# A change to a kernel

A Trainium2 kernel in raw Bass. Each change is traced through the code before it is run; then its result is given, and at the end why.

## The inputs

From the reference program:

~~~python
kernel_name = 'mk_adaln_d1_jaxref_r4_68db62'
~~~

The reference program's inputs, by name, type and shape:

~~~text
L0_attn_x: float32 [8, 512, 256]
L0_attn_wq: float32 [256, 256]
L0_attn_wk: float32 [256, 256]
L0_attn_wv: float32 [256, 256]
L0_attn_wgq: float32 [256, 128]
L0_attn_wgk: float32 [256, 128]
L0_attn_wgv: float32 [256, 128]
L0_attn_r_out_w: float32 [128, 256]
L0_attn_gate_local_w: float32 [16, 16]
L0_attn_gate_remote_w: float32 [16, 16]
L0_attn_w_out: float32 [256, 256]
L0_ffn_gate_w: float32 [16, 256]
L0_ffn_w1: float32 [16, 256, 1024]
L0_ffn_w2: float32 [16, 1024, 256]
L0_c: float32 [8, 256]
L0_wmod: float32 [256, 1536]
~~~

## The kernel

This version passes the check below. Parts that the changes do not touch are left out, as marked.

~~~python
from contextlib import ExitStack
import concourse.bass as bass
from concourse import mybir
ALU = mybir.AluOpType
ACT = mybir.ActivationFunctionType
F32 = mybir.dt.float32
F32R = mybir.dt.float32r
BF16 = mybir.dt.bfloat16
I32 = mybir.dt.int32
AX_X = mybir.AxisListType.X
P = 128
B, S, D = 8, 512, 256
KD = D // P
NT = S // P
H, HD = 16, 16
W = 64
NB = S // W
LH, LD, NL = 8, 128, 64
CH = S // NL
NP = LH // 2
E, HID = 16, 1024
T = B * S
CAP = int(1.25 * T / E)
SLOTS = E * CAP
ROW_X, ROW_P, ROW_T, ROW_G, ROW = D, 2 * D, 2 * D + 1, 2 * D + 2, 2 * D + 3
MH = HID // P
ST = [(0, 128), (128, 128), (256, CAP - 256)]
EPS = 1e-5
BIG = -1.0e30
QPART = [0, 0, 0, 1, 1, 2]
KPART = [0, 1, 2, 0, 1, 0]
KS_ROWS = 16 * len(QPART)
VW = HD + 1
HH = H // 2
SB = 3
SLOT_JOBS = {
    0: ["A.T0", "A.T1"],
# ... lines 38 to 45 stand in the diff
    9: ["C.R1", "D.H0"],
    10: ["L.LT1", "D.H1", "C.R2"],
    11: ["C.R3", "D.LG"],
    12: ["C.PR0"],
    13: ["C.PR1", "D.LOC"],
    14: ["L.LT2", "C.PR2", "C.PR3"],
# ... lines 52 to 63 stand in the diff
FIRST = [j for j in ALL_JOBS if j[0] != "D"]
LAST = [j for j in ALL_JOBS if j[0] != "A"]
EPI = [j for j in ALL_JOBS if j[0] == "D"]
ORDER = {"pro": PRO, "first": FIRST, "mid": ALL_JOBS, "last": LAST, "epi": EPI}
BEFORE = {"pro": [], "first": PRO, "mid": ALL_JOBS, "last": ALL_JOBS, "epi": LAST}
START = {"pro": 0, "first": len(PRO), "mid": len(PRO) + len(FIRST)}
START["last"] = START["mid"] + (B - 2) * len(ALL_JOBS)
START["epi"] = START["last"] + len(LAST)
def batch_of(name, step):
    return {"A": step + 1, "C": step, "L": step, "D": step - 1}[name[0]]
class Job:
    def __init__(self, kind, step, name):
        at = ORDER[kind].index(name)
        turns = (step - 1) if kind == "mid" else 0
        self.bank = (START[kind] + at) % SB
        self.done = START[kind] + at + 1 + len(ALL_JOBS) * turns
        if at >= SB:
            prev = ORDER[kind][at - SB]
            self.before = (prev, batch_of(prev, step))
        elif BEFORE[kind]:
# ... lines 84 to 88 left out
    def __init__(self, sem, per, by=1):
        self.sem, self.per, self.by = sem, per, by
    def at(self, b, k):
        return b * (self.per * self.by) + k * self.by
def bc(ap, shape):
    return ap.to_broadcast(shape)
def adaln_moe_kernel(nc, x, wq, wk, wv, wgq, wgk, wgv, r_out, gl_w, gr_w, w_out, gate_w, w1, w2, c_in, wmod, out):
    top = ExitStack()
    sems = {}
    def sem(name):
        if name not in sems:
            sems[name] = top.enter_context(nc.semaphore(name))
        return sems[name]
    def alloc(ctx, name, shape, dt):
        return ctx.enter_context(nc.sbuf_tensor(name, shape, dt))
    with top:
        qk_d = nc.dram_tensor("qk_parts", [2, 2, 3, D, S], BF16).ap()
# ... lines 106 to 111 left out
        with att:
            def sb(name, shape, dt=F32):
                return alloc(att, name, shape, dt)
# ... lines 115 to 127 left out
            def zero_slots(sp, parts):
                for i in parts:
# ... lines 130 to 142 left out
            with setup:
# ... lines 144 to 161 left out
                with nc.Block() as block:
# ... lines 163 to 189 left out
                    def _(pool):
                        shapes = sem("shapes")
                        n = [0]
                        def select(ap, cond, fill, base, pattern, mult):
                            nc.gpsimd.affine_select(out=ap, in_=ap, compare_op=cond, fill=fill, base=base,
                                                    pattern=pattern, channel_multiplier=mult).then_inc(shapes, 1)
# ... lines 196 to 212 left out
                        nc.gpsimd.iota(token_i[:, :], pattern=[[P, NT]], base=-T - S, channel_multiplier=1).then_inc(shapes, 1)
                    @block.scalar
                    def _(act):
                        act.wait_ge(c_inn, 16 * KD)
                        nc.scalar.activation(c_e[:, :, :], c_t[:, :, :], ACT.Exp, scale=-1.0).then_inc(sem("cond_exp"), 1)
                        hi = sem("weights_hi")
                        act.wait_ge(wv_in, 16 * 4)
                        nc.scalar.activation(wq_h[:, :, :], wq_f[:, :, :], ACT.Copy).then_inc(hi, 1)
                        act.wait_ge(sem("gate_columns"), 2)
                        nc.scalar.activation(wv_h[:, :, :], wv_f[:, :, :], ACT.Copy).then_inc(hi, 1)
                        act.wait_ge(w_in, 16 * 6)
                        nc.scalar.activation(wk_h[:, :, :], wk_f[:, :, :], ACT.Copy).then_inc(hi, 1)
                        nc.scalar.activation(wg_h[:, :, :], wg_f[:, :, :], ACT.Copy).then_inc(hi, 1)
                        act.wait_ge(sem("mod_transposed"), 1)
                        nc.scalar.activation(mod_rows[:, :], ps[1][0:B * 4 * KD, 0:P], ACT.Copy).then_inc(sem("mod_rows_ready"), 1)
# ... lines 228 to 253 left out
                    def _(dve):
# ... lines 255 to 270 left out
                        v.tensor_tensor(c_t[:, :, :], c_t[:, :, :], c_e[:, :, :], ALU.mult).then_inc(sem("silu_ready"), 1)
                        dve.wait_ge(wv_in, 16 * 4)
                        for i in range(2):
                            v.tensor_tensor(gate_tmp[:, i, :, :], wq_f[:, :, :], bc(gates_f[:, i, :].unsqueeze(1), [P, KD, D]),
                                            ALU.mult).then_inc(step, 1)
# ... lines 276 to 298 left out
                        dve.wait_ge(sem("mod_matmul"), 2)
                        v.tensor_copy(mod_t[:, :, 0, :], mod[:, 0])
                        v.tensor_scalar(mod_t[:, :, 1, :], mod[:, 1], 1.0, None, ALU.add)
                        for i, (src, dst) in enumerate(((2, 0), (5, 3))):
                            g = mod_o[:, :, dst, :]
                            then(v.tensor_scalar(mod_s[:, :, i, :], mod[:, src], 0.0, 2.0, ALU.is_ge, ALU.mult))
                            then(v.tensor_scalar(mod_s[:, :, i, :], mod_s[:, :, i, :], 1.0, None, ALU.subtract))
                            then(v.tensor_tensor(g, mod[:, src], mod_s[:, :, i, :], ALU.mult))
                            then(v.tensor_scalar(g, g, 0.25, None, ALU.max))
                            v.tensor_tensor(g, g, mod_s[:, :, i, :], ALU.mult).then_inc(sem("mod_o_ready"), 1)
                        v.tensor_scalar(mod_o[:, :, 1, :], mod[:, 4], 1.0, None, ALU.add)
                        v.tensor_copy(mod_o[:, :, 2, :], mod[:, 3]).then_inc(sem("mod_o_ready"), 1)
                        dve.wait_ge(sem("gate_transposed"), 1)
                        v.tensor_copy(gate_t[:, :, :], ps[4][:, 0:KD * E].rearrange("p (k e) -> p k e", k=KD)).then_inc(step, 1)
            q_st = [sb(f"q_stack{i}", [KS_ROWS + 3, H, S], BF16) for i in range(2)]
            k_st = [sb(f"k_stack{i}", [KS_ROWS + 3, H, W + S], BF16) for i in range(2)]
            v_al = [sb(f"v_aligned{i}", [P, NT, H, VW]) for i in range(2)]
            v_sh = [sb(f"v_shifted{i}", [P, NT, H, VW]) for i in range(2)]
            hT = sb("hT", [P, KD, S])
# ... lines 318 to 324 stand in the diff
            gk_bd = [sb(f"gk_bd{i}", [P, LH, NL]) for i in range(2)]
            gv_bd = [sb(f"gv_bd{i}", [P, NP, 2, HD]) for i in range(2)]
            nmx = sb("nmx", [P, NT, H])
            nmx_r = sb("nmx_r", [P, NT, HH])
            mx_p = [sb(f"mx_parts{i}", [P, NT, P], BF16) for i in range(2)]
            mx_t = [sb(f"mx_t{i}", [P, S], BF16) for i in range(2)]
            NPT = 3
            p_t = [sb(f"p_t{i}", [P, S]) for i in range(NPT)]
            pv_s = sb("pv_s", [P, S])
            o = sb("o", [P, NT, D])
            fac = sb("fac", [P, 2, NT, 4])
            sr = sb("sr", [P, NT, LH, NL])
            rm = sr[:, 0:2, :, :].rearrange("p t h n -> p (t h n)").rearrange("p (t d) -> p t d", d=D)
            rstat = sb("rstat", [P, 3, NT, LH])
            pr_t = sb("pr_t", [P, NP, S])
            rem_t = sb("rem_t", [P, S])
            d_t = sb("d_t", [P, KD, S])
            rows = sb("rows", [P, NT, ROW])
            h2, x1 = rows[:, :, 0:D], rows[:, :, ROW_X:ROW_X + D]
# ... lines 344 to 352 left out
            cand = sb("cand", [P, NT, E])
            loc_e = sb("loc_e", [P, NT, E])
            rt = sb("rt", [P, 8, NT])
            oh = sb("oh", [P, NT, E], BF16)
            seen = sb("seen", [P, NT + 1, E], BF16)
            slot_i = [sb(f"slot_i{i}", [P, NT], I32) for i in range(2)]
            S1 = [ps[0], ps[1]]
            S2 = [ps[2], ps[3]]
            PV = ps[4]
            RING = [ps[5], ps[6], ps[7]]
            def sig(name, per, by=1):
                return Signal(sem(name), per, by)
            x_in = sig("x_in", 1, 16)
            ln1_ready = sig("ln1_ready", NT)
            modb_ready = sig("modb_ready", 1)
            hT_ready = sig("hT_ready", KD)
            hTh_ready = sig("hTh_ready", KD)
            hTl_ready = sig("hTl_ready", KD)
# ... lines 371 to 377 stand in the diff
            gexp_ready = sig("gate_exp_ready", NT)
            gate_ready = sig("gate_ready", 1)
            s1_full, s1_free = sig("s1_full", 18), sig("s1_free", 18)
            mxp_ready = sig("max_parts_ready", 2)
            s2_full, exp_ready, pv_done = sig("s2_full", H), sig("exp_ready", H), sig("pv_done", H)
            pv_out = sig("pv_out", 4)
            lt_done = sig("local_done", 4)
            ring_full = sem("ring_full")
            rshift_ready, rexp_ready, rinv_ready = sig("r_shift_ready", NT), sig("r_exp_ready", NT), sig("r_inv_ready", NT)
            rprob_ready, prt_ready = sig("r_prob_ready", NT), sig("prt_ready", NT)
            remt_ready, rm_ready = sig("rem_t_ready", 1), sig("rm_ready", 2)
            o_ready, ot_ready = sig("o_ready", 2), sig("o_t_ready", 2)
            ao_ready, x1_ready, x1_stored = sig("attn_out_ready", 2), sig("x1_ready", 2), sig("x1_stored", 1, 16)
            xres_in, modbc_in = sig("x_again_in", 1, 16), sig("mod_bc_in", 1, 16)
            h2n_ready, h2_ready, h2t_ready = sig("h2_norm_ready", 2), sig("h2_ready", 2), sig("h2_t_ready", 2)
            lg_ready, lge_ready, oh_ready, slot_ready = sig("lg_ready", 1), sig("lg_exp_ready", 1), sig("onehot_ready", 1), sig("slot_ready", 1)
            scattered = sig("scattered", NT, 16)
# ... lines 395 to 401 stand in the diff
            rmax_chain = sig("r_max_chain", NT)
            ln2_chain, route_chain = sig("ln2_chain", 2 * NT + 1), sig("route_chain", 13)
            add_chain = sig("modulate_chain", 2)
            read_by = {"A.GQ": (gq_ready, 1), "A.GK": (gk_ready, 1), "A.GV": (gk_ready, 2), "C.RP": (remt_ready, 1),
                       "D.LG": (lg_ready, 1), "D.LOC": (loc_ready, 1)}
            for i in range(2):
                read_by.update({f"A.T{i}": (hT_ready, i + 1), f"A.Q{i}": (rest_ready, i + 1), f"A.K{i}": (rest_ready, i + 3),
                                f"C.RO{i}": (rm_ready, i + 1), f"D.OT{i}": (ot_ready, i + 1), f"D.WO{i}": (ao_ready, i + 1),
                                f"D.H{i}": (h2t_ready, i + 1)})
            for i in range(4):
                read_by.update({f"A.V{i}": (gexp_ready, i + 1), f"C.R{i}": (rshift_ready, i + 1),
                                f"C.PR{i}": (prt_ready, i + 1), f"L.LT{i}": (lt_done, i + 1)})
            def steps(run):
                run("pro", -1, 1)
                run("first", 0, 0)
                run("mid", 1, 1)
                with run.engine.Fori(0, (B - 4) // 2) as i:
                    run("mid", i * 2 + 2, 0)
# ... lines 420 to 438 left out
            def is0(b):
                return isinstance(b, int) and b == 0
            def norm_batch(kind, s, slot, at):
                if kind == "pro" and slot == 0:
                    return 0
                if slot == at and kind in ("pro", "first", "mid") and not (isinstance(s, int) and s + 2 >= B):
                    return s + 2
                return None
            with nc.Block() as block:
                @block.tensor
                def _(pe):
# ... lines 450 to 471 left out
                    def proj(job, b, hi, lo, c0):
                        r = bank(job)
                        pe.wait_ge(hTl_ready.sem, hTl_ready.at(b, KD))
                        mm3(r[:, :], halves(hi, lo, c0, P), halves(hT_h, hT_l, 0, S)).then_inc(ring_full, 1)
# ... lines 476 to 561 left out
                    def s1_bank(b, job):
                        n = S1_ORDER.index(job)
                        if not (is0(b) and n < 2):
                            pe.wait_ge(s1_free.sem, s1_free.at(b, n - 1))
                        return S1[n % 2]
                    def scores_q(b, p, h):
                        if h == 0:
                            pe.wait_ge(stack_in.sem, stack_in.at(b, 12))
                        r = s1_bank(b, h)
                        mm(r[:, :], ident_b[:, :], mask_q[:, :, :], start=True, stop=False, skip_group_check=True)
                        for w in range(NB):
                            t, a = divmod(w, 2)
                            last = mm(r[64 * a:64 * a + 64, t * P:(t + 1) * P], q_st[p][0:KS_ROWS, h, w * W:(w + 1) * W],
                                      k_st[p][0:KS_ROWS, h, w * W:w * W + 2 * W], start=False, stop=(w == NB - 1), skip_group_check=True)
                        last.then_inc(s1_full.sem, 1)
                    def max_rows(b, p, half):
                        pe.wait_ge(mxp_ready.sem, mxp_ready.at(b, half + 1))
                        r = s1_bank(b, f"M{half}")[:, 0:S // 2].bitcast(BF16)
                        for t in range(NT):
                            last = tr(r[:, t * P:(t + 1) * P], mx_p[half][:, t, :], ident_b[:, :])
                        last.then_inc(s1_full.sem, 1)
                    def s1_jobs(b, p, jobs):
                        for job in jobs:
                            if isinstance(job, int):
                                scores_q(b, p, job)
                            else:
                                max_rows(b, p, int(job[1]))
# ... lines 589 to 594 stand in the diff
                        r = S2[h % 2]
                        mm(r[:, :], ident_b[:, :], mask_k[:, :, :], start=True, stop=False, skip_group_check=True)
                        for w in range(NB):
                            last = mm(r[:, w * W:(w + 1) * W], k_st[p][:, h, w * W:w * W + 2 * W],
                                      q_st[p][:, h, w * W:(w + 1) * W], start=False, stop=(w == NB - 1), skip_group_check=True)
                        last.then_inc(s2_full.sem, 1)
                    def weigh_values(b, p, h):
                        if h == 0:
                            pe.wait_ge(v_shifted.sem, v_shifted.at(b, 2))
                        if h % 4 == 0 and not (is0(b) and h == 0):
                            pe.wait_ge(pv_out.sem, pv_out.at(b, h // 4))
                        pe.wait_ge(exp_ready.sem, exp_ready.at(b, h + 1))
                        g = h % 4
                        for w in range(NB):
                            v = v_al[p][:, w // 2, h, :] if w % 2 else v_sh[p][:, w // 2, h, :]
                            last = mm(PV[32 * g:32 * g + VW, w * W:(w + 1) * W], v, p_t[h % NPT][:, w * W:(w + 1) * W],
                                      start=True, stop=True, skip_group_check=True)
                        last.then_inc(pv_done.sem, 1)
                    def head(kind, s, c, slot):
                        if kind in ("first", "mid", "last"):
                            s1_jobs(s, c, S1_NOW.get(slot, []))
                            if kind != "last":
                                s1_jobs(s + 1, 1 - c, S1_NEXT.get(slot, []))
# ... lines 618 to 621 left out
                        elif kind == "pro" and slot == 16:
                            for at in range(17):
                                s1_jobs(0, 0, S1_NEXT.get(at, []))
                    pe.wait_ge(blanks, N_BLANKS)
                    steps(Run(pe, {"T": job_T, "Q": job_Q, "K": job_K, "GQ": job_GQ, "V": job_V, "GK": job_GK, "GV": job_GV,
                                   "R": job_R, "PR": job_PR, "RP": job_RP, "RO": job_RO, "LT": job_LT, "OT": job_OT,
                                   "WO": job_WO, "H": job_H, "LG": job_LG, "LOC": job_LOC}, head))
                @block.scalar
                def _(act):
                    def full(job):
                        act.wait_ge(ring_full, job.done)
                        return RING[job.bank]
                    def job_T(job, b, p, k):
                        r = full(job)
                        act.wait_ge(modb_ready.sem, modb_ready.at(b, 1))
                        if not is0(b):
                            act.wait_ge(hbar_ready.sem, hbar_ready.at(b - 1, KD))
                            act.wait_ge(hTl_ready.sem, hTl_ready.at(b - 1, KD))
                        nc.scalar.activation(hT[:, k, :], r[:, :], ACT.Identity, bias=mod_b[:, 0, k:k + 1],
# ... lines 641 to 649 stand in the diff
                        first_part(job, b, 2 + m, 1.0)
                    def job_GQ(job, b, p, m):
                        r = full(job)
                        nc.scalar.activation(gq_t[p][:, :], r[:, :], ACT.Copy, scale=HD ** -0.5).then_inc(gq_ready.sem, 1)
                    def job_V(job, b, p, t):
                        r = full(job)
                        nc.scalar.activation(v_al[p][:, t, :, 0:HD], r[:, 0:D].rearrange("p (h d) -> p h d", d=HD),
                                             ACT.Copy).then_inc(v_ready.sem, 1)
                        nc.scalar.activation(gates[p][:, t, :], r[:, D:VG], ACT.Exp, scale=-1.0).then_inc(gexp_ready.sem, 1)
                    def latent_exp(b, t):
                        act.wait_ge(rshift_ready.sem, rshift_ready.at(b, t + 1))
                        nc.scalar.activation(sr[:, t, :, :], sr[:, t, :, :], ACT.Exp).then_inc(rexp_ready.sem, 1)
                    def job_PR(job, b, p, t):
                        r = full(job)
                        nc.scalar.activation(pr_t[:, :, t * P:(t + 1) * P], r[:, :].rearrange("p (q n) -> p q n", q=NP),
                                             ACT.Copy).then_inc(prt_ready.sem, 1)
                    def job_RP(job, b, p, m):
                        r = full(job)
                        nc.scalar.activation(rem_t[:, :], r[:, :], ACT.Copy).then_inc(remt_ready.sem, 1)
                    def pair_out(job, j, ready):
                        r = full(job)
                        nc.scalar.activation(d_t[:, :, 2 * j * P:(2 * j + 2) * P].rearrange("p k (t n) -> p t k n", t=2),
                                             r[:, :].rearrange("p (t k n) -> p t k n", t=2, k=KD), ACT.Copy).then_inc(ready.sem, 1)
# ... lines 673 to 679 left out
                    def head(kind, s, c, slot):
                        if kind not in ("first", "mid", "last"):
                            return
                        if slot in (5, 9, 13, 16):
                            g = {5: 0, 9: 1, 13: 2, 16: 3}[slot]
                            act.wait_ge(pv_done.sem, pv_done.at(s, 4 * g + 4))
                            nc.scalar.activation(pv_s[:, :], PV[:, :], ACT.Copy).then_inc(pv_out.sem, 1)
                        if slot < H:
                            act.wait_ge(s2_full.sem, s2_full.at(s, slot + 1))
                            if not (is0(s) and slot < NPT):
# ... lines 690 to 693 left out
                    steps(Run(act, {"T": job_T, "Q": job_Q, "K": job_K, "GQ": job_GQ, "V": job_V, "PR": job_PR,
                                    "RP": job_RP, "OT": job_OT, "H": job_H, "LG": job_LG}, head))
                @block.vector
                def _(dve):
# ... lines 698 to 713 left out
                    def norm_apply(x_, y_, b, rstd, ready, per_pair):
                        dve.wait_ge(rstd.sem, rstd.at(b, 1))
                        for t in range(NT):
                            last = v.tensor_scalar(y_[:, t, :], x_[:, t, :], ln_mv[:, t, 0:1], ln_rs[:, t:t + 1], ALU.subtract, ALU.mult)
                            if (t + 1) % per_pair == 0:
                                last.then_inc(ready.sem, 1)
                    def first_stats(b):
                        dve.wait_ge(x_in.sem, x_in.at(b, 1))
                        norm_stats(xin, b, ln1_chain, var1_ready)
                    def first_norm(b):
                        norm_apply(xin, xin, b, rstd1_ready, ln1_ready, 1)
                        if not is0(b):
                            dve.wait_ge(hT_ready.sem, hT_ready.at(b - 1, KD))
                        v.tensor_copy(mod_b[:, :, :], mod_t[:, b, :, :]).then_inc(modb_ready.sem, 1)
                    def job_T(job, b, p, k):
                        dve.wait_ge(hT_ready.sem, hT_ready.at(b, k + 1))
                        v.tensor_copy(hT_h[:, k, :], hT[:, k, :]).then_inc(hTh_ready.sem, 1)
                        chained(v.tensor_reduce(hbar[:, k, 0, :], hT[:, k, :].rearrange("p (n c) -> p n c", c=CH), AX_X, ALU.add),
                                hbar_chain, b, k + 1)
                        v.tensor_copy(hbar[:, k, 1, :], hbar[:, k, 0, :]).then_inc(hbar_ready.sem, 1)
                    def part_rest(job, b, m, scale):
                        r = RING[job.bank]
# ... lines 736 to 745 stand in the diff
                        part_rest(job, b, 2 + m, 1.0)
                    def job_V(job, b, p, t):
                        if t == NT - 1:
                            dve.wait_ge(gexp_ready.sem, gexp_ready.at(b, NT))
                            chained(v.tensor_scalar(gates[p][:, :, :], gates[p][:, :, :], 1.0, None, ALU.add), gate_chain, b, 1)
                            v.reciprocal(gates[p][:, :, :], gates[p][:, :, :]).then_inc(gate_ready.sem, 1)
                    def job_GK(job, b, p, m):
                        r = full(job)
                        v.scalar_tensor_tensor(gk_bd[p][:, :, :], bc(r[:, 0:NL].unsqueeze(1), [P, LH, NL]), 1.0 / CH,
                                               bc(head_rows[:, :].unsqueeze(2), [P, LH, NL]), ALU.mult, ALU.mult).then_inc(gk_ready.sem, 1)
                    def job_GV(job, b, p, m):
                        r = full(job)
                        v.scalar_tensor_tensor(gv_bd[p][:, :, :, :], r[:, 0:LD].rearrange("p (q e d) -> p q e d", q=NP, e=2), 1.0 / CH,
                                               pair_rows[:, :, :, :], ALU.mult, ALU.mult).then_inc(gk_ready.sem, 1)
                    def job_R(job, b, p, t):
                        r = full(job)
                        r3 = r[:, :].rearrange("p (h n) -> p h n", h=LH)
                        chained(v.tensor_reduce(rstat[:, 0, t, :], r3, AX_X, ALU.max, negate=True), rmax_chain, b, t + 1)
# ... lines 764 to 770 left out
                    def job_RO(job, b, p, j):
                        r = full(job)
                        dve.wait_ge(gate_ready.sem, gate_ready.at(b, 1))
                        if not is0(b):
                            dve.wait_ge(o_ready.sem, o_ready.at(b - 1, 2))
                        v.tensor_tensor(rm[:, 2 * j:2 * j + 2, :].rearrange("p t (h d) -> p t h d", d=HD),
                                        r[:, :].rearrange("p (t h d) -> p t h d", t=2, d=HD),
                                        bc(gates[p][:, 2 * j:2 * j + 2, H:2 * H].unsqueeze(3), [P, 2, H, HD]),
                                        ALU.mult).then_inc(rm_ready.sem, 1)
                    def job_LT(job, b, p, g):
# ... lines 781 to 784 left out
                        chained(v.tensor_tensor(fac[:, 1, :, :], fac[:, 0, :, :], gates[p][:, :, 4 * g:4 * g + 4], ALU.mult),
                                lt_chain, b, 2 * g + 2)
                        v.tensor_tensor(o[:, :, g * 64:g * 64 + 64].rearrange("p t (h d) -> p t h d", d=HD), r4[:, :, :, 0:HD],
                                        bc(fac[:, 1, :, :].unsqueeze(3), [P, NT, 4, HD]), ALU.mult).then_inc(lt_done.sem, 1)
                    def job_WO(job, b, p, j):
                        r = full(job)
                        dve.wait_ge(modbc_in.sem, modbc_in.at(b, 1))
                        if not is0(b):
                            dve.wait_ge(scattered.sem, scattered.at(b - 1, NT))
                        v.tensor_tensor(h2[:, 2 * j:2 * j + 2, :], r[:, :].rearrange("p (t d) -> p t d", t=2),
                                        bc(mod_bc[:, 0:1, :], [P, 2, D]), ALU.mult).then_inc(ao_ready.sem, 1)
# ... lines 796 to 800 left out
                    def job_LG(job, b, p, j):
# ... lines 802 to 806 left out
                        chained(v.tensor_scalar(cand[:, :, :], lg[:, :, :], 0.0, -float(E), ALU.is_ge, ALU.mult), route_chain, b, 2)
# ... lines 808 to 812 left out
                        if not is0(b):
# ... lines 814 to 825 left out
                        v.tensor_scalar(rows[:, :, ROW_T], rows[:, :, ROW_T], float(S), None, ALU.add)
                        v.tensor_scalar(rows[:, :, ROW_G], rows[:, :, ROW_G], 4.0, None, ALU.add)
                    def job_LOC(job, b, p, j):
                        r = full(job)
                        v.tensor_tensor(loc_e[:, :, :], r[:, 0:NT * E].rearrange("p (t e) -> p t e", e=E), oh[:, :, :],
                                        ALU.mult).then_inc(loc_ready.sem, 1)
# ... lines 832 to 834 left out
                        chained(v.scalar_tensor_tensor(rt[:, 5, :], rt[:, 1, :], float(CAP), rt[:, 3, :], ALU.mult, ALU.add),
                                route_chain, b, 12)
                        chained(v.scalar_tensor_tensor(rt[:, 6, :], rt[:, 5, :], -1.0, rt[:, 4, :], ALU.add, ALU.mult), route_chain, b, 13)
# ... lines 838 to 853 left out
                    def max_rows_out(b, half):
                        n = S1_ORDER.index(f"M{half}")
                        dve.wait_ge(s1_full.sem, s1_full.at(b, n + 1))
                        v.tensor_copy(mx_t[half][:, :], S1[n % 2][:, 0:S // 2].bitcast(BF16)).then_inc(s1_free.sem, 1)
                    def s1_jobs(b, jobs):
                        for job in jobs:
                            if isinstance(job, int):
                                take_max(b, job)
                            else:
                                max_rows_out(b, int(job[1]))
                    def head(kind, s, c, slot):
                        if kind in ("first", "mid", "last"):
                            s1_jobs(s, S1_NOW.get(slot, []))
                            if S1_PARTS.get(slot) == 1:
                                max_parts(s, 1)
                            if kind != "last":
                                s1_jobs(s + 1, S1_NEXT.get(slot, []))
                                if S1_PARTS.get(slot) == 0:
                                    max_parts(s + 1, 0)
                            if slot in R_SUM:
                                latent_sum(s, R_SUM[slot])
                        elif kind == "pro" and slot == 16:
                            for at in range(17):
# ... lines 877 to 886 stand in the diff
                            if slot == NORM2:
                                second_stats(s - 1)
                            if slot == NORM2 + 1:
# ... lines 890 to 896 stand in the diff
                    v.memset(PV[:, :], 0.0).then_inc(blanks, 3)
                    v.tensor_copy(rows[:, :, ROW_T], token_i[:, :])
                    v.memset(rows[:, :, ROW_G], -1.0)
                    steps(Run(dve, {"T": job_T, "Q": job_Q, "K": job_K, "V": job_V, "GK": job_GK, "GV": job_GV, "R": job_R,
                                    "RO": job_RO, "LT": job_LT, "WO": job_WO, "LG": job_LG, "LOC": job_LOC}, head))
                @block.gpsimd
                def _(pool):
                    g = nc.gpsimd
                    def job_T(job, b, p, k):
                        pool.wait_ge(hTh_ready.sem, hTh_ready.at(b, k + 1))
# ... lines 907 to 913 stand in the diff
                    def job_K(job, b, p, m):
                        third_part(b, 2 + m)
                    def latent_prob(b, t):
                        pool.wait_ge(rinv_ready.sem, rinv_ready.at(b, t + 1))
                        g.tensor_tensor(sr[:, t, :, :], sr[:, t, :, :], bc(rstat[:, 1, t, :].unsqueeze(2), [P, LH, NL]),
                                        ALU.mult).then_inc(rprob_ready.sem, 1)
                    def add_latent(b):
                        pool.wait_ge(lt_done.sem, lt_done.at(b, 4))
                        pool.wait_ge(rm_ready.sem, rm_ready.at(b, 2))
                        for j in range(2):
                            g.tensor_tensor(o[:, 2 * j:2 * j + 2, :], o[:, 2 * j:2 * j + 2, :], rm[:, 2 * j:2 * j + 2, :],
                                            ALU.add).then_inc(o_ready.sem, 1)
                    def job_WO(job, b, p, j):
                        pool.wait_ge(ao_ready.sem, ao_ready.at(b, j + 1))
                        pool.wait_ge(xres_in.sem, xres_in.at(b, 1))
                        g.tensor_tensor(x1[:, 2 * j:2 * j + 2, :], x1[:, 2 * j:2 * j + 2, :], h2[:, 2 * j:2 * j + 2, :],
                                        ALU.add).then_inc(x1_ready.sem, 1)
                    def modulate(b, p):
                        for j in range(2):
                            pool.wait_ge(h2n_ready.sem, h2n_ready.at(b, j + 1))
                            h = h2[:, 2 * j:2 * j + 2, :]
                            g.tensor_tensor(h, h, bc(mod_bc[:, 1:2, :], [P, 2, D]), ALU.mult).then_inc(add_chain.sem, 1)
                            pool.wait_ge(add_chain.sem, add_chain.at(b, j + 1))
                            g.tensor_tensor(h, h, bc(mod_bc[:, 2:3, :], [P, 2, D]), ALU.add).then_inc(h2_ready.sem, 1)
                    def job_LOC(job, b, p, j):
                        pool.wait_ge(slot_ready.sem, slot_ready.at(b, 1))
                        pool.wait_ge(h2_ready.sem, h2_ready.at(b, 2))
                        pool.wait_ge(slots_zeroed, 16 * N_ZERO)
                        g.tensor_tensor(turn[:, :], blank_row[:, :], blank_row[:, :], ALU.add)
                        for t in range(NT):
                            g.indirect_dma_start(xs_d, bass.IndirectOffsetOnAxis(slot_i[p][:, t:t + 1], 0), rows[:, t, :], None,
                                                 bounds_check=SLOTS - 1, oob_is_err=False).then_inc(scattered.sem, 16)
                    def inverse_deviation(b, var, rstd):
# ... lines 947 to 956 stand in the diff
                            latent_prob(s, R_SUM[slot])
# ... lines 958 to 963 stand in the diff
                    pool.wait_ge(scattered.sem, scattered.at(B - 1, NT))
                @block.sync
                def _(sp):
                    xv = x.rearrange("b (t p) d -> b p t d", p=P)
                    def max_beside_q(b, p, half):
                        sp.wait_ge(s1_free.sem, s1_free.at(b, S1_ORDER.index(f"M{half}") + 1))
                        for j in range(3):
                            sp.dma_start(q_st[p][KS_ROWS + j:KS_ROWS + j + 1, half * HH:(half + 1) * HH, :],
                                         mx_t[half][j * HH:(j + 1) * HH, :]).then_inc(max_in.sem, 16)
                    def head(kind, s, c, slot):
                        if kind == "last" and slot == 4:
                            max_beside_q(s, c, 1)
                        if kind in ("pro", "first", "mid") and slot == 16:
                            max_beside_q(s + 1, 1 - c, 0)
                        b = norm_batch(kind, s, slot, 1)
                        if b is not None:
                            if not is0(b):
                                sp.wait_ge(hT_ready.sem, hT_ready.at(b - 1, KD))
                                sp.dma_start(xin[:, :, :], xv[b]).then_inc(x_in.sem, 16)
# ... lines 983 to 1000 stand in the diff
                                sp.dma_start(v_sh[p][64:128, :, :, :], v_al[p][0:64, :, :, :]).then_inc(v_shifted.sem, 16)
                                sp.dma_start(v_sh[p][0:64, 1:NT, :, :], v_al[p][64:128, 0:NT - 1, :, :]).then_inc(v_shifted.sem, 16)
                                if kind in ("pro", "first"):
                                    zero_slots(sp, range(3, 6) if kind == "pro" else range(6, N_ZERO))
                        if kind in ("mid", "last", "epi"):
                            b, p = s - 1, 1 - c
                            if slot == 0:
                                if not is0(b):
                                    sp.wait_ge(x1_stored.sem, x1_stored.at(b - 1, 1))
                                    sp.wait_ge(scattered.sem, scattered.at(b - 1, NT))
                                sp.dma_start(x1[:, :, :], xv[b]).then_inc(xres_in.sem, 16)
                                sp.dma_start(mod_bc[:, :, :], mod_d[b, 0:3, :].unsqueeze(0).to_broadcast([P, 3, D])).then_inc(modbc_in.sem, 16)
                            if slot == 6:
                                sp.wait_ge(x1_ready.sem, x1_ready.at(b, 2))
                                sp.dma_start(out.rearrange("b (t p) d -> b p t d", p=P)[b], x1[:, :, :]).then_inc(x1_stored.sem, 16)
                    steps(Run(sp, {}, head))
                    sp.wait_ge(x1_stored.sem, x1_stored.at(B - 1, 1))
        ffn = ExitStack()
        with ffn:
# ... lines 1020 to 1062 left out
            with nc.Block() as block:
# ... lines 1064 to 1146 left out
                def _(act):
                    def split_rows(e):
# ... lines 1149 to 1151 left out
                        for k in range(KD):
                            nc.scalar.activation(xt_h[:, k, :], XT[k][:, 0:CAP], ACT.Copy).then_inc(xth_ready.sem, 1)
                    def split_w1(j, p, e):
# ... lines 1155 to 1157 left out
                        for k in range(KD):
                            nc.scalar.activation(w1_h[:, k, :], w1_f[p][:, k, :], ACT.Copy).then_inc(w1h_ready.sem, 1)
                    def run(kind, j, p, e):
# ... lines 1161 to 1163 left out
                        for m in range(MH):
                            act.wait_ge(up_full.sem, up_full.at(e, m + 1))
                            nc.scalar.activation(h_h[:, m, :], UP[m % NU][:, 0:CAP], ACT.Relu).then_inc(hh_ready.sem, 1)
                            if m % 2 == 1:
                                c = slice(m - 1, m + 1)
                                nc.scalar.activation(w2_h[:, c, :], w2_f[p][:, c, :], ACT.Copy).then_inc(w2h_ready.sem, 1)
# ... lines 1170 to 1173 left out
                        for k in range(KD):
                            act.wait_ge(down_full.sem, down_full.at(e, k + 1))
                            nc.scalar.activation(y_t[:, k, :], YA[k][:, 0:CAP], ACT.Copy).then_inc(yt_ready.sem, 1)
# ... lines 1177 to 1180 left out
                def _(dve):
# ... lines 1182 to 1214 left out
                    def weigh(j, p, e):
# ... lines 1216 to 1219 left out
                        for i, n in enumerate(SR):
                            y = YT[:, i * D:(i + 1) * D] if i < 2 else LASTROWS[0:n, 0:D]
                            v.scalar_tensor_tensor(y_s[0:n, i, :], y, res[p][0:n, i, ROW_P - D:ROW_P - D + 1], gb[p][0:n, i, :],
                                                   ALU.mult, ALU.mult).then_inc(y_weighed.sem, 1)
# ... lines 1224 to 1255 left out
def kernel(**inputs):
# ... lines 1257 to 1265 left out
    args.append(nc.dram_tensor("out_rows", (B, S, D), F32, kind="ExternalOutput").ap())
# ... lines 1267 to 1269 left out
~~~

## The check

Each version is built for the chip and then run in the instruction-level simulator with its race detector on. The run must end, and the outputs must be finite and agree with the reference within bounds. A version can fail by a data race, a semaphore race, a deadlock, NaN or inf, wrong values, a read of memory that it has not written, or a refusal by the build. The simulator fills memory that was never written with NaN and refuses most reads of bytes that still belong to an earlier tile.

## Change 1, to the kernel above

~~~diff
--- before.py
+++ after.py
@@ -38,8 +38,8 @@
     1: ["D.OT0", "D.OT1"],
     2: ["A.Q0", "A.Q1"],
     3: ["A.K0", "A.K1"],
-    4: ["D.WO0", "D.WO1", "A.GQ"],
-    5: ["A.V0"],
+    4: ["D.WO0", "D.WO1"],
+    5: ["A.GQ", "A.V0"],
     6: ["L.LT0", "A.V1"],
     7: ["A.V2", "A.V3"],
     8: ["A.GK", "A.GV", "C.R0"],
@@ -52,12 +52,13 @@
     15: ["C.RP"],
     16: ["C.RO0", "C.RO1", "L.LT3"],
 }
-S1_NEXT = {9: [0, 1], 10: [2], 11: [3, 4], 12: [5, 6], 13: [7, 8], 14: [9], 15: ["M0", 10], 16: [11, 12]}
-S1_NOW = {0: [13], 1: [14], 2: [15], 4: ["M1"]}
+S1_NEXT = {8: [0], 9: [1], 10: [2], 11: [3], 12: [4], 13: [5], 14: [6, 7], 15: ["M0", 8], 16: [9, 10]}
+S1_NOW = {0: [11, 12], 1: [13, 14], 2: [15], 4: ["M1"]}
 S1_ORDER = [j for s in range(17) for j in S1_NEXT.get(s, [])] + [j for s in range(17) for j in S1_NOW.get(s, [])]
 S1_PARTS = {14: 0, 3: 1}
 R_EXP = {9: 0, 10: 1, 11: 2, 12: 3}
 R_SUM = {10: 0, 11: 1, 12: 2, 13: 3}
+NORM1 = 5
 NORM2 = 7
 ALL_JOBS = [j for s in range(17) for j in SLOT_JOBS[s]]
 PRO = [j for j in ALL_JOBS if j[0] == "A"]
@@ -318,7 +319,7 @@
             hT_h, hT_l = sb("hT_h", [P, KD, S], F32R), sb("hT_l", [P, KD, S], F32R)
             hbar = sb("hbar", [P, KD, 2, NL])
             mod_b = sb("mod_b", [P, 2, KD])
-            parts = [sb(f"parts{i}", [P, 3, S], BF16) for i in range(2)]
+            parts = [sb(f"parts{i}", [P, 3, S], BF16) for i in range(3)]
             rest = [sb(f"rest{i}", [P, S]) for i in range(2)]
             gates = [sb(f"gates{i}", [P, NT, 2 * H]) for i in range(2)]
             gq_t = [sb(f"gq_t{i}", [P, S]) for i in range(2)]
@@ -371,7 +372,8 @@
             hbar_ready = sig("hbar_ready", KD)
             p1_ready, p2_ready, p3_ready = sig("part1_ready", 4), sig("part2_ready", 4), sig("part3_ready", 4)
             rest_ready = sig("rest_ready", 4)
-            parts_stored = [sig(f"parts_stored{i}", 2, 16) for i in range(2)]
+            PB, PTURN = (0, 1, 2, 0), (0, 0, 0, 1)
+            parts_stored = [sig(f"parts_stored{i}", PB.count(i), 16) for i in range(3)]
             stack_in, max_in = sig("stack_in", 12, 16), sig("max_in", 6, 16)
             gq_ready, gk_ready = sig("gq_ready", 1), sig("gk_ready", 2)
             v_ready, v_shifted = sig("v_ready", NT), sig("v_shifted", 2, 16)
@@ -395,7 +397,8 @@
             loc_ready = sig("loc_ready", 1)
             var1_ready, rstd1_ready = sig("var1_ready", 1), sig("rstd1_ready", 1)
             var2_ready, rstd2_ready = sig("var2_ready", 1), sig("rstd2_ready", 1)
-            blanks, N_BLANKS = sem("buffers_blanked"), 13
+            ones_set = sem("ones_rows_set")
+            blanks, N_BLANKS = sem("buffers_blanked"), 11
             ln1_chain, hbar_chain = sig("ln1_chain", 2 * NT + 1), sig("hbar_chain", KD)
             gate_chain, mx_chain = sig("gate_chain", 1), sig("max_chain", 8)
             r_chain, lt_chain = sig("r_chain", 2 * NT), sig("lt_chain", 8)
@@ -589,6 +592,8 @@
                     def scores_k(b, p, h):
                         half, n = divmod(h, HH)
                         if n == 0:
+                            if is0(b):
+                                pe.wait_ge(ones_set, 2)
                             pe.wait_ge(max_in.sem, max_in.at(b, 3 * half + 3))
                         if not (is0(b) and h < 2):
                             pe.wait_ge(exp_ready.sem, exp_ready.at(b, h - 1))
@@ -641,9 +646,11 @@
                                              scale=mod_b[:, 1, k:k + 1]).then_inc(hT_ready.sem, 1)
                     def first_part(job, b, m, scale):
                         r = full(job)
-                        if not (is0(b) and m < 2):
-                            act.wait_ge(parts_stored[m % 2].sem, parts_stored[m % 2].at(b, m // 2))
-                        nc.scalar.activation(parts[m % 2][:, 0, :], r[:, :], ACT.Copy, scale=scale).then_inc(p1_ready.sem, 1)
+                        if PTURN[m] == 1:
+                            act.wait_ge(parts_stored[PB[m]].sem, parts_stored[PB[m]].at(b, 1))
+                        elif not is0(b):
+                            act.wait_ge(parts_stored[PB[m]].sem, parts_stored[PB[m]].at(b - 1, PB.count(PB[m])))
+                        nc.scalar.activation(parts[PB[m]][:, 0, :], r[:, :], ACT.Copy, scale=scale).then_inc(p1_ready.sem, 1)
                     def job_Q(job, b, p, m):
                         first_part(job, b, m, HD ** -0.5)
                     def job_K(job, b, p, m):
@@ -736,10 +743,10 @@
                         dve.wait_ge(p1_ready.sem, p1_ready.at(b, m + 1))
                         if not (is0(b) and m < 2):
                             dve.wait_ge(p3_ready.sem, p3_ready.at(b, m - 1))
-                        v.scalar_tensor_tensor(rest[m % 2][:, :], r[:, :], scale, parts[m % 2][:, 0, :], ALU.mult,
+                        v.scalar_tensor_tensor(rest[m % 2][:, :], r[:, :], scale, parts[PB[m]][:, 0, :], ALU.mult,
                                                ALU.subtract).then_inc(rest_ready.sem, 1)
                         dve.wait_ge(rest_ready.sem, rest_ready.at(b, m + 1))
-                        v.tensor_copy(parts[m % 2][:, 1, :], rest[m % 2][:, :]).then_inc(p2_ready.sem, 1)
+                        v.tensor_copy(parts[PB[m]][:, 1, :], rest[m % 2][:, :]).then_inc(p2_ready.sem, 1)
                     def job_Q(job, b, p, m):
                         part_rest(job, b, m, HD ** -0.5)
                     def job_K(job, b, p, m):
@@ -877,10 +884,10 @@
                                 s1_jobs(0, S1_NEXT.get(at, []))
                                 if S1_PARTS.get(at) == 0:
                                     max_parts(0, 0)
-                        b = norm_batch(kind, s, slot, 14)
+                        b = norm_batch(kind, s, slot, NORM1)
                         if b is not None:
                             first_stats(b)
-                        b = norm_batch(kind, s, slot, 15)
+                        b = norm_batch(kind, s, slot, NORM1 + 1)
                         if b is not None:
                             first_norm(b)
                         if kind in ("mid", "last", "epi"):
@@ -890,7 +897,6 @@
                                 second_norm(s - 1)
                     for i in range(2):
                         v.memset(k_st[i][0:KS_ROWS, :, 0:W], 0.0).then_inc(blanks, 1)
-                        v.memset(k_st[i][KS_ROWS:KS_ROWS + 3, :, :], 1.0).then_inc(blanks, 1)
                         v.memset(v_al[i][:, :, :, HD:VW], 1.0).then_inc(blanks, 1)
                         v.memset(v_sh[i][0:64, 0, :, :], 0.0).then_inc(blanks, 1)
                         v.memset(mx_p[i][:, :, :], 0.0).then_inc(blanks, 1)
@@ -907,7 +913,7 @@
                         g.tensor_tensor(hT_l[:, k, :], hT[:, k, :], hT_h[:, k, :].bitcast(F32), ALU.subtract).then_inc(hTl_ready.sem, 1)
                     def third_part(b, m):
                         pool.wait_ge(p2_ready.sem, p2_ready.at(b, m + 1))
-                        g.tensor_tensor(parts[m % 2][:, 2, :], rest[m % 2][:, :], parts[m % 2][:, 1, :],
+                        g.tensor_tensor(parts[PB[m]][:, 2, :], rest[m % 2][:, :], parts[PB[m]][:, 1, :],
                                         ALU.subtract).then_inc(p3_ready.sem, 1)
                     def job_Q(job, b, p, m):
                         third_part(b, m)
@@ -947,10 +953,12 @@
                         pool.wait_ge(var.sem, var.at(b, 1))
                         g.tensor_tensor(ln_rs[:, :], ln_ve[:, :], neg_half[:, :], ALU.pow).then_inc(rstd.sem, 1)
                     def head(kind, s, c, slot):
+                        if kind == "pro" and slot in (2, 16):
+                            ones_rows(slot // 16)
                         if slot == 0:
                             if kind in ("mid", "last", "epi"):
                                 add_latent(s - 1)
-                        b = norm_batch(kind, s, slot, 14)
+                        b = norm_batch(kind, s, slot, NORM1)
                         if b is not None:
                             inverse_deviation(b, var1_ready, rstd1_ready)
                         if slot in R_SUM and kind in ("first", "mid", "last"):
@@ -958,6 +966,8 @@
                         if slot == NORM2 and kind in ("mid", "last", "epi"):
                             inverse_deviation(s - 1, var2_ready, rstd2_ready)
                             modulate(s - 1, 1 - c)
+                    def ones_rows(i):
+                        g.memset(k_st[i][KS_ROWS:KS_ROWS + 3, :, :], 1.0).then_inc(ones_set, 1)
                     g.memset(neg_half[:, :], -0.5).then_inc(sem("exponent_set"), 1)
                     pool.wait_ge(sem("exponent_set"), 1)
                     steps(Run(pool, {"T": job_T, "Q": job_Q, "K": job_K, "WO": job_WO, "LOC": job_LOC}, head))
@@ -983,18 +993,18 @@
                         if kind in ("pro", "first", "mid"):
                             b, p = s + 1, 1 - c
                             if slot == 4:
-                                for m in range(4):
-                                    if m == 2 and kind != "pro":
-                                        max_beside_q(s, c, 1)
-                                    sp.wait_ge(p3_ready.sem, p3_ready.at(b, m + 1))
-                                    sp.dma_start(qk_d[p, m // 2, :, (m % 2) * P:(m % 2 + 1) * P, :].rearrange("j r n -> r j n"),
-                                                 parts[m % 2][:, :, :]).then_inc(parts_stored[m % 2].sem, 16)
                                 for kq, (dst, off, slots) in enumerate(((q_st[p], 0, QPART), (k_st[p], W, KPART))):
-                                    for i in range(2):
-                                        sp.wait_ge(parts_stored[i].sem, parts_stored[i].at(b, kq + 1))
+                                    for m in (2 * kq, 2 * kq + 1):
+                                        sp.wait_ge(p3_ready.sem, p3_ready.at(b, m + 1))
+                                        sp.dma_start(qk_d[p, kq, :, (m % 2) * P:(m % 2 + 1) * P, :].rearrange("j r n -> r j n"),
+                                                     parts[PB[m]][:, :, :]).then_inc(parts_stored[PB[m]].sem, 16)
+                                    for m in (2 * kq, 2 * kq + 1):
+                                        sp.wait_ge(parts_stored[PB[m]].sem, parts_stored[PB[m]].at(b, PTURN[m] + 1))
                                     for n, part in enumerate(slots):
                                         sp.dma_start(dst[16 * n:16 * n + 16, :, off:off + S],
                                                      qk_d[p, kq, part, :, :].rearrange("(h r) n -> r h n", r=HD)).then_inc(stack_in.sem, 16)
+                                    if kq == 0 and kind != "pro":
+                                        max_beside_q(s, c, 1)
                             if slot == 8:
                                 sp.wait_ge(blanks, N_BLANKS)
                                 sp.wait_ge(v_ready.sem, v_ready.at(b, NT))
~~~

### Trace

1. Hunks in order.
- `SLOT_JOBS`: `A.GQ` moves from the end of slot 4 to the start of slot 5.
- `S1_NEXT`, `S1_NOW` respread; `NORM1 = 5`.
- `parts` grows from 2 to 3 buffers; `PB`, `PTURN` and three `parts_stored` signals.
- New semaphore `ones_set`; `N_BLANKS` 13 to 11.
- PE `scores_k`: `wait_ge(ones_set, 2)` for batch 0.
- ACT `first_part`, DVE `part_rest`, Pool `third_part`: index `PB[m]`; new ACT waits.
- DVE and Pool heads: first norm moves from slots 14/15 to 5/6; touches `xin`, `mod_b`, `ln_mv`, `ln_rs`, `ln_ve`.
- The ones memset of `k_st` rows 96..98 moves from DVE to Pool, pro slots 2 and 16.
- SP slot 4: stores and stack loads regrouped per `kq`; `max_beside_q` moves behind the q loads.

2. Job order. The flattened list still reads `D.WO0, D.WO1, A.GQ, A.V0`, so `ALL_JOBS`, banks and `ring_full` counts keep their values. `S1_ORDER` stays 0..7, M0, then 8..15, M1 in place of 0..9, M0, 10..15, M1: 18 entries, matching `sig("s1_full", 18)`. Heads 0..7 are issued by slot 14 (`14: [6, 7]`), where `S1_PARTS` puts `max_parts(.., 0)` after `s1_jobs`; M0 follows at slot 15. Head 15 is at slot 2, `max_parts(s, 1)` at 3, M1 at 4. Both halves have their eight heads first.

3. Blanks. The DVE loop drops from 5 to 4 increments per trip: 8, plus `then_inc(blanks, 3)` gives 11, equal to the new `N_BLANKS`.

4. Ones rows. Pool writes partitions 96..98 of an SBUF tile, a legal target starting on a quadrant. `slot // 16` gives 0 and 1, so `ones_set` reaches 2 within pro. Does head run at pro slot 16? The PE head has `kind == "pro" and slot == 16`, so heads run there. `scores_q` reads only `0:KS_ROWS`; `scores_k` reads all rows, after `pe.wait_ge(ones_set, 2)` at step 0, which also covers buffer 1. The stack DMAs write rows 0..95 only. `ones_rows` is defined after `head` but before `steps(...)` calls it.

5. `parts_stored` counts. Per batch: buffer 0 gets 2 stores, buffers 1 and 2 one each. m=3 (buffer 0) waits `at(b, 1)` = 32b+16, the store of m=0. For m=0, b=1 the wait is `at(0, 2)` = 32; for m=1 and m=2 it is `at(0, 1)` = 16. For b=7: 224 and 112. Can two DMAs in flight fill one count? The m=3 store waits `p3_ready.at(b, 4)`, which follows the ACT write that waited for 32b+16, so buffer 0 never has two stores in flight. SP waits 32b+16 and 16b+16 for `kq` 0, 16b+16 and 32b+32 for `kq` 1: the stores just issued. DVE and Pool writes into `parts` follow `p1_ready` and `p2_ready`, hence the ACT wait.

6. `stack_in`. It is one semaphore for 12 DMAs, and PE waits `at(b, 12)`, the whole total. The DMAs of batch b+1 follow `p3_ready` of b+1, which needs PE's projections in the next step, after PE passed that wait at slot 8. No mixing of counts is possible.

7. New hazard: q stack loads issued without `p3_ready` 3 and 4. At step s they overwrite `q_st[1-c]` rows 0..95, last read by `scores_k(s-1)`. They follow `p3_ready.at(s+1, 2)`, produced from the `A.Q1` matmul at step s slot 2, behind all step s-1 matmuls on PE; the Trainium skill, PSUM page, states matmuls complete in program order. Closed by `sp.wait_ge(p3_ready.sem, p3_ready.at(b, m + 1))`.

8. Cycle through SP? SP order: q stores, q loads, `max_beside_q(s, c, 1)` waiting for M1's copy (PE and DVE slot 4), then k stores. K1 on ACT (slot 3) needs only the m=0 store, issued before that wait. M1 needs `max_parts(s, 1)` at DVE slot 3. `D.WO0` needs `xres_in` from SP slot 0. `scores_q(s+1, 0)` at slot 8 needs `stack_in`, done from slot 4. No cycle there. `max_in` order is unchanged: half 0 at slot 16, half 1 at slot 4.

9. First norm at slot 5. `first_stats(s+2)` waits `x_in.at(s+2, 1)`; SP loads `xin` at slot 1 after `hT_ready.at(b-1, KD)` from slot 0. `norm_batch` returns 0 at pro slot 0 for every `at`, and 1 at pro slot 5/6. `mod_b` is rewritten after `dve.wait_ge(hT_ready.sem, hT_ready.at(b - 1, KD))`, and the in-place `xin` write follows the load. PE reads batch s+2 only in the next step.

10. Shared statistics. `ln_mv`, `ln_rs`, `ln_ve` serve both norms. New DVE order in a mid step: slot 5 `first_stats`, slot 6 `first_norm`, slot 7 `second_stats`, slot 8 `second_norm`.
- `ln_ve`: Pool reads it at slot 5, DVE waits `rstd1_ready` at slot 6, `second_stats` writes later. Ordered.
- `ln_rs`: Pool writes at slot 5 after `var1_ready`; the prior reader is `second_norm` of the previous step on DVE. Pool's slot 7 write follows `var2_ready`, an increment on a DVE instruction later than `first_norm`'s reads.
- `ln_mv`: can `second_stats` overwrite it while `first_norm` still reads? Both are on DVE, whose queue the same skill page calls strict FIFO; it is a write after a read. Between them lie the `mod_b` copy, DVE's `job_LT` of slot 6 (`L.LT0`, with `chained` waits on its own instructions) and, at slot 7, `take_max`-free head work. `chained` waits on a DVE semaphore raised by an instruction issued after the four `tensor_scalar` reads. The body of `norm_stats` is left out.
- In `first` and pro there is no second norm; in `last` and `epi` no first norm. At s=6, `s + 2 >= B` returns None; loop steps 2..5 give batches 4..7.

11. Pool order at slot 5. `inverse_deviation` waits `var1_ready` from DVE's slot 5 head. DVE reaches it after slot 4 jobs: `job_WO` needs `ring_full` and `scattered.at(b-1, NT)` from an earlier step. Pool's earlier work, `job_WO` at slot 4, needs `ao_ready` from DVE slot 4. DVE slot 6 waits for Pool slot 5. All these edges point to the same slot or an earlier one. In pro, batch 1's stats need `hT_ready.at(0, 2)`, from slot 0.

12. Space. `parts2` adds 3×512×2 = 3072 bytes per partition. The total cannot be formed: lines 115 to 127 and 344 to 352 are left out. The printed stacks alone take 2×16384 + 2×18432 = 69632 bytes, and the other printed tiles about 100 KiB, so the margin is unknown but no printed line shows an overflow. One more `parts_stored` and `ones_set` add two semaphores.

13. Weighing. Counts agree at 11, 2, and per-buffer store totals; no wait cycle was found; each new read has a writer and a wait. The riskiest new access is the write to `ln_mv` by `second_stats` one slot after `first_norm` reads it, separated by DVE program order and the `chained(...)` waits of `job_LT` at slot 6, with Pool's `ln_rs` write held by `pool.wait_ge(var.sem, var.at(b, 1))`. SBUF space is the second open risk. The version is forecast to pass.

Verdict before the run: it passes the check (chance of passing: 77 in 100).

### Result

The version failed with a data race.

~~~text
RaceCondition: Serialization hazard (Pool instruction with Q7 core 6 writing SBUF partitions 96-111 then Pool instruction with Q7 core 0 writing SBUF partitions 96-111): the earlier instruction is Pool instruction #24 and engine Pool is only synchronized with Pool instructions through #22 when the current instruction issues; two Q7 cores both reading, or both writing, the same 16 SBUF partitions at the same time can corrupt data and hang the Pool engine (seen on trn2 hardware). Make the Pool engine wait for the earlier instruction's completion before it issues the current one.
Earlier instruction:
I-7584 :  PL TensorTensor wait:S[hTh_ready]>=2 out=[dt.float32r@hT_l_set+512:[[1024, 128], [1, 512]]] in=[dt.float32@hT_set+512:[[1024, 128], [1, 512]], dt.float32@hT_h_set+512:[[1024, 128], [1, 512]]] op=AluOpType.subtract  update:S[hTl_ready]++1
Current instruction:
I-7585 :  PL Memset out=[dt.bfloat16@k_stack0_set+884736:[[9216, 3], [1, 9216]]] mode=Const constant=16256  update:S[ones_rows_set]++1
~~~

## Trying a fix

The message sets Pool #24, the `hT_l` subtract of `job_T` k=1, against the `memset` of `k_stack0`. Pool cores are counted from an operand's start partition. The subtract starts at 0, so its core 6 writes 96-111; `ones_rows(0)` starts at 96, so core 0 writes there. The change put this memset on Pool at pro slot 2 with no wait, and Pool was synchronized only through #22. A repair can wait for `hTl_ready.at(0, KD)` before it. The same slip stands behind it: `third_part` and later full-height instructions need `ones_set` first. At pro slot 16 the second memset follows four `third_part` writes and batch 1's `inverse_deviation`, so waits for `p3_ready.at(0, 4)` and `rstd1_ready.at(1, 1)` can stand before it. Waits inside `ones_rows` cover all four borders and keep the memsets on Pool at their slots.

~~~diff
--- before.py
+++ after.py
@@ -968,5 +968,11 @@
                             modulate(s - 1, 1 - c)
                     def ones_rows(i):
+                        if i == 0:
+                            pool.wait_ge(hTl_ready.sem, hTl_ready.at(0, KD))
+                        else:
+                            pool.wait_ge(p3_ready.sem, p3_ready.at(0, 4))
+                            pool.wait_ge(rstd1_ready.sem, rstd1_ready.at(1, 1))
                         g.memset(k_st[i][KS_ROWS:KS_ROWS + 3, :, :], 1.0).then_inc(ones_set, 1)
+                        pool.wait_ge(ones_set, i + 1)
                     g.memset(neg_half[:, :], -0.5).then_inc(sem("exponent_set"), 1)
                     pool.wait_ge(sem("exponent_set"), 1)
~~~

Each memset now has a completion wait on both sides. The waited counts are 2 for `hTl_ready`, 4 for `p3_ready`, 2 for `rstd1_ready`, then 1 and 2 for `ones_set`; all come from Pool instructions already issued, so no cycle forms. No count or buffer changes. The remaining risk is a second fault hidden until now, above all the shared norm statistics at slots 5 to 8 or the regrouped SP order. The patch itself is likely enough. Chance of passing: 82 in 100.

The patched version passed the check.

With the message, the pass bears out that the first memset needed a Pool wait on completion in front of it. For the other three borders it shows only that the waits together are enough. The patched version was not run on a chip. The patch cures the fault and keeps the memsets on Pool at their slots. It gives up overlap between neighbouring Pool instructions at two points of pro. No run tested any of the waits alone.

## Why change 1 failed

Two Q7 cores must not both read, or both write, the same 16 partitions at once, even in different tensors; this rule comes from the message, which says that such overlap can corrupt data and hang Pool on trn2. The Trainium skill, "GPSIMD Engine Reference", states that consecutive Pool instructions are no barrier between cores. Before the change the memset ran on DVE, so the pair of Pool instructions in the message did not exist.

The trace in hindsight. Step 4 stopped short. Its sentence "Pool writes partitions 96..98 of an SBUF tile, a legal target starting on a quadrant." is true, but the step checked legality and the PE reader, and never listed the memset's neighbours on Pool. Step 11 walked Pool order at slot 5 and the work before it at slot 4, not at slots 2 and 16 of pro.

The printed code shows the gap. `ones_rows` held no wait, and slot 1 has only D jobs, so in pro it stood between the full-width `job_T` and `third_part`. A three-partition write at `KS_ROWS` called for the question of which core serves it.

Step 13 forecast a pass, which was false, and ranked `ln_mv` as the riskiest access. The message does not name it, and the patched version passes with that schedule and the third `parts` buffer of step 12 unchanged. The counts in steps 2, 3 and 5 hold.

To carry over. When an instruction moves onto Pool, list the Pool instructions before and after it with the start partition of each operand, since the cores are counted from there. Where two of them make different cores both read, or both write, the same 16 partitions, check that a Pool wait on completion separates them, even where the tensors differ.
